# A change to a kernel

A Trainium2 kernel in raw Bass. Each change is traced through the code before it is run; then its result is given, and at the end why.

## The inputs

From the reference program:

~~~python
kernel_name = 'mk_gps_d2_gnn_r8_85b6b7'
~~~

The reference program's inputs, by name, type and shape:

~~~text
x: float32 [1250, 768]
src: int32 [20000]
dst: int32 [20000]
L0_gnn_W: float32 [768, 768]
L0_gnn_b: float32 [768]
L0_mix_proj: float32 [256, 64]
L0_mix_ln1_g: float32 [768]
L0_mix_ln1_b: float32 [768]
L0_mix_ln2_g: float32 [768]
L0_mix_ln2_b: float32 [768]
L0_mix_W1: float32 [768, 384]
L0_mix_b1: float32 [384]
L0_mix_W2: float32 [384, 768]
L0_mix_b2: float32 [768]
L0_ffn_router_w: float32 [8, 768]
L0_ffn_w_fc: float32 [8, 768, 384]
L0_ffn_b_fc: float32 [8, 384]
L0_ffn_w_proj: float32 [8, 384, 768]
L0_ffn_b_proj: float32 [8, 768]
L1_gnn_W1: float32 [768, 256]
L1_gnn_a_src1: float32 [4, 64]
L1_gnn_a_dst1: float32 [4, 64]
L1_gnn_b1: float32 [256]
L1_gnn_W2: float32 [256, 256]
L1_gnn_a_src2: float32 [1, 256]
L1_gnn_a_dst2: float32 [1, 256]
L1_gnn_b2: float32 [256]
L1_gnn_Wm1: float32 [256, 256]
L1_gnn_bm1: float32 [256]
L1_gnn_Wm2: float32 [256, 768]
L1_gnn_bm2: float32 [768]
L1_mix_w_qkv: float32 [768, 2304]
L1_mix_w_proj: float32 [768, 768]
L1_mix_ln_in_g: float32 [768]
L1_mix_ln_in_b: float32 [768]
L1_mix_ln_out_g: float32 [768]
L1_mix_ln_out_b: float32 [768]
L1_ffn_Wg: float32 [768, 4]
L1_ffn_bg: float32 [4]
L1_ffn_W1: float32 [4, 768, 384]
L1_ffn_b1: float32 [4, 384]
L1_ffn_W2: float32 [4, 384, 768]
L1_ffn_b2: float32 [4, 768]
~~~

## The kernel

This version passes the check below. Parts that the changes do not touch are left out, as marked.

~~~python
from contextlib import ExitStack
import concourse.bass as bass
from concourse import mybir
F32 = mybir.dt.float32
BF16 = mybir.dt.bfloat16
F16 = mybir.dt.float16
I32 = mybir.dt.int32
U32 = mybir.dt.uint32
U16 = mybir.dt.uint16
ALU = mybir.AluOpType
ACT = mybir.ActivationFunctionType
AX = mybir.AxisListType
N, D = 1250, 768
PT = 125
NT = N // PT
KD = D // 128
HALF = D // 2
# ... lines 18 to 28 left out
KF = F0 // 128
HID, HEADS1 = 256, 4
# ... lines 31 to 158 left out
def halves(ap):
    return ap.rearrange("p (a n) -> p a n", a=2)
# ... lines 161 to 202 left out
def ffn_and_counts(nc, k, a):
    split, iotas, zeroed, looped, hot, counted, kept, added, totalled, degreed, rooted = (
        k.sem(f"count_{s}") for s in ("split", "iota", "zeroed", "looped", "hot", "counted", "kept", "added", "totalled",
                                      "degreed", "rooted"))
    stats, aggregated, deviation, inverse, normal, turned, stored = (
        k.sem(f"ln2_{s}") for s in ("stats", "aggr", "std", "rstd", "normal", "turned", "stored"))
# ... lines 209 to 212 left out
    with ExitStack() as ctx:
        sb = lambda n, sh, d=F32: ctx.enter_context(nc.sbuf_tensor(n, sh, d))
        A, B, G = sb("ffn0_w1", [128, KD, F0]), sb("ffn0_w2", [128, KF, D]), sb("ffn0_h", [128, KF, N])
        ba, bb, gb, gc = sb("ffn0_b1", [128, KF]), sb("ffn0_b2", [PT, D]), sb("gcn_b", [PT, D]), sb("ln2_gc", [128, 2, KD])
        st, mv = sb("ln2_st", [PT, NT, 2, 6]), sb("ln2_mv", [PT, NT, 2])
        std, rstd, H = sb("ln2_sd", [PT, NT]), sb("ln2_rs", [PT, NT]), sb("ln2_H", [PT, 3, D])
# ... lines 219 to 223 left out
        root, half = sb("gcn_root", [PT, NT]), NT // 2
        bank = lambda p, n: k.PS[0:PT, 4 + p % 4, 0:n]
        with nc.Block() as block:
            @block.sync
            def _(sp):
# ... lines 229 to 232 left out
                sp.dma_start(A[:], chunks_of(a["L0_mix_W1"])).then_inc(weights, 16)
# ... lines 234 to 243 left out
            def _(pe):
# ... lines 245 to 258 left out
                def turn(t):
                    pe.wait_ge(normal, t + 1)
                    if t >= 1:
                        pe.wait_ge(stored, t)
                    for c in range(KD):
                        mm = pe.transpose(k.PS[:, c // 3, (c % 3) * PT:(c % 3 + 1) * PT],
                                          H[:, t % 3, c * 128:(c + 1) * 128], k.ident[0:PT, 0:PT])
                    mm.then_inc(turned, 1)
                def up(i):
                    (lo, n), f = CHUNKS[i // KF], i % KF
                    pe.wait_ge(stored, (lo + n) // PT)
# ... lines 270 to 307 left out
            def _(act):
# ... lines 309 to 315 left out
                def fold(t):
                    act.wait_ge(turned, t + 1)
# ... lines 318 to 321 left out
                    ins.then_inc(stored, 1)
# ... lines 323 to 331 left out
                def deviate(i):
                    tiles = slice(half * i, half * (i + 1))
                    act.wait_ge(aggregated, half * (i + 1))
# ... lines 335 to 360 left out
                act.activation(root[:], k.PS[0:PT, 4, 0:NT], ACT.Sqrt).then_inc(rooted, 1)
            @block.vector
            def _(dve):
# ... lines 364 to 377 left out
                def normalise(t):
                    if t >= 3:
                        dve.wait_ge(turned, t - 2)
                    dve.tensor_scalar(H[:, t % 3, :], k.XN[:, t, :], mv[:, t, 0:1], rstd[:, t:t + 1],
                                      ALU.subtract, ALU.mult).then_inc(normal, 1)
# ... lines 383 to 386 left out
                def take(t):
                    dve.wait_ge(out, t + 1)
                    dve.wait_ge(rested, t + 1)
                    dve.tensor_tensor(halves(k.X[:, t, :]), pair_bank(k, t), halves(k.X[:, t, :]), ALU.add).then_inc(taken, 1)
# ... lines 391 to 400 left out
                def measure(i):
                    for t in range(half * i, half * (i + 1)):
                        for h in range(2):
                            dve.bn_stats(st[:, t, h, :], k.XN[:, t, h * HALF:(h + 1) * HALF]).then_inc(stats, 1)
                    dve.wait_ge(stats, 2 * half * (i + 1))
                    for t in range(half * i, half * (i + 1)):
                        dve.bn_aggr(mv[:, t, :], st[:, t, :, :]).then_inc(aggregated, 1)
                def invert(i):
                    tiles = slice(half * i, half * (i + 1))
                    dve.wait_ge(aggregated, half * (i + 1))
                    dve.wait_ge(deviation, i + 1)
                    dve.reciprocal(rstd[:, tiles], std[:, tiles]).then_inc(inverse, 1)
# ... lines 413 to 468 left out
                dve.wait_ge(rooted, 1)
                dve.reciprocal(k.dinv[:], root[:]).then_inc(rooted, 1)
# ... lines 471 to 473 left out
def opening(nc, k, a):
    stats, aggregated, root0, root1, small, normal, turned, stored = (
        k.sem(f"ln0_{s}") for s in ("stats", "aggr", "root0", "root1", "small", "normal", "turned", "stored"))
    weights, made, taken = (k.sem(f"features_{s}") for s in ("weights", "made", "taken"))
    kept = [k.sem(f"features_kept{i}") for i in range(2)]
    folds, affine, gained, rows, plain, squared, summed, ones = (
        k.sem(f"heads_{s}") for s in ("folds", "affine", "gained", "rows", "plain", "squared", "summed", "ones"))
    loaded, proj_turned, copied = (k.sem(f"proj_{s}") for s in ("loaded", "turned", "copied"))
    k.edges_placed = k.lasting_sem("edges_placed")
    with ExitStack() as ctx:
# ... lines 484 to 491 left out
        pair = lambda t: k.PS[0:PT, 2 + 2 * (t % 2):4 + 2 * (t % 2), 0:HALF]
        with nc.Block() as block:
# ... lines 494 to 517 left out
            def _(pe):
                def features(t):
                    if t == 0:
                        pe.wait_ge(weights, 16)
                    pe.wait_ge(stored, t + 1)
# ... lines 523 to 529 left out
                for t in range(NT):
                    pe.wait_ge(normal, t + 1)
                    if t >= 1:
                        pe.wait_ge(stored, t)
# ... lines 534 to 536 left out
                    mm.then_inc(turned, 1)
# ... lines 538 to 549 left out
            def _(act):
                def take(t):
# ... lines 552 to 554 left out
                    act.activation(halves(HS[:, t % 4, :]), pair(t), ACT.Copy, scale=std1[:, t:t + 1]).then_inc(taken, 1)
                act.wait_ge(aggregated, NT)
                act.activation(col(std0[:]), mv[:, :, 1:2], ACT.Sqrt, bias=k.ln_eps[0:PT, :]).then_inc(root0, 1)
                act.wait_ge(small, 3)
# ... lines 559 to 561 left out
                for t in range(NT):
                    act.wait_ge(turned, t + 1)
# ... lines 564 to 571 left out
                    ins.then_inc(stored, 1)
                    if t >= 1:
                        take(t - 1)
                    for i in SQUARES.get(t, ()):
# ... lines 576 to 578 left out
                        act.activation(by_head(squares[:, i % 2, :]), k.HV[:, i, :, 0:DH0], ACT.Square).then_inc(squared, 1)
                take(NT - 1)
            @block.vector
            def _(dve):
# ... lines 583 to 588 left out
                def plain_rows(t):
                    dve.wait_ge(turned, t + 1)
# ... lines 591 to 593 left out
                def sums(t):
                    dve.wait_ge(squared, t + 1)
                    dve.tensor_reduce(k.DG[:, t, :], by_head(squares[:, t % 2, :]), AX.X, ALU.add).then_inc(summed, 1)
                for t in range(NT):
                    if t % 2 == 0:
                        dve.wait_ge(k.x_loaded[t // 2], BOTH)
                    for h in range(2):
                        dve.bn_stats(st[:, t, h, :], k.X[:, t, h * HALF:(h + 1) * HALF]).then_inc(stats, 1)
                dve.wait_ge(stats, 2 * NT)
                for t in range(NT):
                    dve.bn_aggr(mv[:, t, :], st[:, t, :, :]).then_inc(aggregated, 1)
                link = Chain(dve, small)
                dve.wait_ge(aggregated, NT)
# ... lines 607 to 613 left out
                for t in range(NT):
                    dve.tensor_scalar(k.XN[:, t, :], k.X[:, t, :], mv[:, t, 0:1], r01[:, t:t + 1],
                                      ALU.subtract, ALU.mult).then_inc(normal, 1)
                edges.vector(dve)
                dve.wait_ge(normal, NT)
# ... lines 619 to 640 left out
def gcn(nc, k, a, load_more, route):
# ... lines 642 to 644 left out
    with ExitStack() as ctx:
        block_of = ctx.enter_context(nc.sbuf_tensor("gcn_block", [PT, 2, NT, PT], F32))
        with nc.Block() as block:
# ... lines 648 to 701 left out
            def _(dve):
# ... lines 703 to 706 left out
                for t in range(NT):
                    dve.wait_ge(summed, t + 1)
                    dve.scalar_tensor_tensor(out=halves(k.X[:, t, :]), in0=pair_bank(k, t), scalar=dinv[:, t:t + 1],
                                             in1=halves(k.X[:, t, :]), op0=ALU.mult, op1=ALU.add).then_inc(added, 1)
# ... lines 711 to 718 left out
def favor(nc, k, a, background=None):
# ... lines 720 to 723 left out
    with ExitStack() as ctx:
# ... lines 725 to 729 left out
        RM, NB, SK, pk, g1, NK = (sb("fav_RM", [PT, 2, NT]), sb("fav_NB", [PT, 2, NT]), sb("fav_SK", [PT, NT]),
# ... lines 731 to 737 left out
        with nc.Block() as block:
# ... lines 739 to 749 left out
            def _(pe):
                def turn_q(h, j, g):
# ... lines 752 to 757 left out
                    mm.then_inc(s["turned"], 1)
# ... lines 759 to 779 left out
                def quad(h0, first, last):
                    for j in range(4):
# ... lines 782 to 785 left out
                        for g in range(G5):
# ... lines 787 to 789 left out
                            if g == 0:
                                pe.wait_ge(s["top"], h + 1)
                                pe.matmul(k.PS[0:PT, 7, 128:129], k.ones[0:1, 0:PT], g1[:], start=True, stop=True)\
# ... lines 793 to 839 left out
            def _(act):
# ... lines 841 to 858 left out
                def quad(h0, pair0, first, last):
                    for j in range(4):
                        h = h0 + j
                        before = not (first and j == 0)
                        if j % 2 == 0 and not (last and j == 2):
                            act.activation(htp[:, (j // 2 + 1) % 2, :], k.FT[:, bass.ds(pair0 + (j // 2 + 1), 1), :]
                                           .rearrange("p o n -> p (o n)"), ACT.Copy).then_inc(s["copied"], 1)
                        for g in range(G5):
                            if not (last and j == 3):
                                exps(h + 1, (j + 1) % 4, g)
                            act.wait_ge(s["turned"], G5 * h + (g + 1))
# ... lines 870 to 881 left out
                act.activation(htp[:, 0, :], k.FT[:, 0, :], ACT.Copy).then_inc(s["copied"], 1)
# ... lines 883 to 891 left out
            def _(dve):
# ... lines 893 to 905 left out
                def finish(h):
                    dve.wait_ge(s["num"], h + 1)
                    dve.reciprocal(RD[:].rearrange("p (b c o) -> p b c o", b=2, o=1), NUM[:, :, :, DH0:DH0 + 1])\
# ... lines 909 to 916 left out
                def quad(h0, first, last):
                    for j in range(4):
                        h = h0 + j
                        dve.wait_ge(s["peakT"], h + 1)
                        dve.reduce_max(g1[:], k.PS[0:1, 7, 0:PT], AX.X).then_inc(s["top"], 1)
                        for g in range(G5):
                            if not (last and j == 3):
# ... lines 924 to 947 left out
class Mlp:
    def __init__(self, nc, k, name, w1, b1, func, w2, b2, src, chunks, hidden, ctx):
        sb = lambda n, sh: ctx.enter_context(nc.sbuf_tensor(f"{name}_{n}", sh, F32))
        self.k, self.weights, self.func, self.src, self.chunks = k, (w1, b1, w2, b2), func, src, chunks
        self.loaded, self.made, self.stored, self.out, self.added, self.rested = (
            k.sem(f"{name}_{s}") for s in ("loaded", "hidden", "stored", "out", "added", "rested"))
        self.outs = hidden // 128
        self.A, self.B = sb("w1", [128, chunks, hidden]), sb("w2", [128, self.outs, D])
        self.ba, self.bb, self.G = sb("b1", [128, self.outs]), sb("b2", [PT, D]), sb("h", [128, self.outs, N])
    def load(self, sp):
        w1, b1, w2, b2 = self.weights
        sp.dma_start(self.A[:], chunks_of(w1)).then_inc(self.loaded, 16)
# ... lines 960 to 964 left out
    def up(self, pe):
        pe.wait_ge(self.loaded, 48 + BOTH)
        for i in range(self.outs * len(CHUNKS)):
            (lo, n), f = CHUNKS[i // self.outs], i % self.outs
            if i >= 2:
                pe.wait_ge(self.stored, i - 1)
            for c in range(self.chunks):
                mm = pe.matmul(self.k.PS[:, 2 + i % 2, 0:n], self.A[:, c, f * 128:(f + 1) * 128],
                               self.src[:, c, lo:lo + n], start=(c == 0), stop=(c == self.chunks - 1))
            mm.then_inc(self.made, 1)
    def scalar(self, act):
        act.wait_ge(self.loaded, 48 + BOTH)
        for i in range(self.outs * len(CHUNKS)):
            (lo, n), f = CHUNKS[i // self.outs], i % self.outs
            act.wait_ge(self.made, i + 1)
            act.activation(self.G[:, f, lo:lo + n], self.k.PS[:, 2 + i % 2, 0:n], self.func,
                           bias=self.ba[:, f:f + 1]).then_inc(self.stored, 1)
    def down(self, pe, t):
        if t == 0:
            pe.wait_ge(self.stored, self.outs * len(CHUNKS))
        if t >= 2:
            pe.wait_ge(self.added, t - 1)
        for h in range(2):
            for c in range(self.outs):
                mm = pe.matmul(self.k.PS[0:PT, 2 * (t % 2) + h, 0:HALF], self.G[:, c, t * PT:(t + 1) * PT],
                               self.B[:, c, h * HALF:(h + 1) * HALF], start=(c == 0), stop=(c == self.outs - 1))
        mm.then_inc(self.out, 1)
    def vector(self, dve, t):
# ... lines 993 to 999 left out
        dve.tensor_tensor(halves(k.X[:, t, :]), pair_bank(k, t), halves(k.X[:, t, :]), ALU.add).then_inc(self.added, 1)
        dve.wait_ge(self.added, t + 1)
class RowRouter:
    TURN, SCORE = 4, 6
    def __init__(self, nc, k, name, gate, gate_bias, experts, top, transposed, ctx):
# ... lines 1005 to 1009 left out
        self.mv, self.std, self.rstd = sb("mv", [PT, NT, 2]), sb("std", [PT, NT]), sb("rstd", [PT, NT])
        self.LG, self.M8, self.I8 = sb("LG", [PT, NT, 8]), sb("M8", [PT, NT, 8]), sb("I8", [PT, NT, 8], U32)
        (self.loaded, self.gates, self.counted, self.aggregated, self.deviation, self.inverse, self.normal,
         self.turned, self.stored, self.scored, self.copied, self.back, self.padded, self.logits, self.best, self.chosen) = (
            k.sem(f"{name}_{n}") for n in ("loaded", "gates", "counted", "aggr", "std", "rstd", "normal", "turned",
                                           "stored", "scored", "copied", "back", "padded", "logits", "best", "chosen"))
# ... lines 1016 to 1024 left out
    def keep(self, sp, also=None):
        k = self.k
        for t in range(NT):
            sp.wait_ge(self.normal, t + 1)
# ... lines 1029 to 1051 left out
    def statistics(self, dve, t):
        k = self.k
        for h in range(2):
            dve.bn_stats(k.ST[:, t, h, :], k.X[:, t, h * HALF:(h + 1) * HALF]).then_inc(self.counted, 1)
        dve.wait_ge(self.counted, 2 * (t + 1))
        dve.bn_aggr(self.mv[:, t, :], k.ST[:, t, :, :]).then_inc(self.aggregated, 1)
    def root(self, act, t):
        act.wait_ge(self.aggregated, t + 1)
        act.activation(self.std[:, t:t + 1], self.mv[:, t, 1:2], ACT.Sqrt, bias=self.k.ln_eps[0:PT, :])\
            .then_inc(self.deviation, 1)
    def normalise(self, dve, t):
        dve.wait_ge(self.deviation, t + 1)
        dve.reciprocal(self.rstd[:, t:t + 1], self.std[:, t:t + 1]).then_inc(self.inverse, 1)
        dve.wait_ge(self.inverse, t + 1)
        if t >= 2:
            dve.wait_ge(self.turned, t - 1)
            dve.wait_ge(self.kept[t % 2], BOTH * (t // 2))
        dve.tensor_scalar(self.Z[:, t % 2, :], self.k.X[:, t, :], self.mv[:, t, 0:1], self.rstd[:, t:t + 1],
                          ALU.subtract, ALU.mult).then_inc(self.normal, 1)
    def turn(self, pe, t):
        k = self.k
        pe.wait_ge(self.normal, t + 1)
        if t:
            pe.wait_ge(self.stored, t)
        for c in range(KD):
            mm = pe.transpose(k.PS[:, self.TURN + c // 3, (c % 3) * PT:(c % 3 + 1) * PT],
                              self.Z[:, t % 2, c * 128:(c + 1) * 128], k.ident[0:PT, 0:PT])
        mm.then_inc(self.turned, 1)
    def store(self, act, t):
        k = self.k
        act.wait_ge(self.turned, t + 1)
        if t >= 2:
            act.wait_ge(self.scored, t - 1)
        act.activation(self.F[:, t % 2].rearrange("p (a b) n -> p a b n", a=2),
                       k.PS[:, self.TURN:self.TURN + 2, 0:3 * PT].rearrange("p a (b n) -> p a b n", b=3),
                       ACT.Copy).then_inc(self.stored, 1)
    def score(self, pe, t):
# ... lines 1089 to 1091 left out
        pe.wait_ge(self.stored, t + 1)
# ... lines 1093 to 1132 left out
class Bins:
    def __init__(self, nc, k, name, ids, columns, bins, group, groups, POS, BG, bank, ctx):
# ... lines 1135 to 1139 left out
        self.most = -(-columns * PT // group)
# ... lines 1141 to 1143 left out
        self.more, self.late, self.place, self.bg = (sb("more", [PT, bins, self.most]), sb("late", [PT, groups, bins]),
                                                     sb("place", [PT, columns]), sb("bg", [PT, groups]))
# ... lines 1146 to 1164 left out
    def put(self, dve):
        k, columns, bins, group, most, link = self.k, self.columns, self.bins, self.group, self.most, self.link
        hot, scan, zero, base, ng, cum, off = self.hot, self.scan, self.zero, self.base, self.ng, self.cum, self.off
        more, place, POS = self.more, self.place, self.POS
        before, tot = self.sums[:, 0, :], self.sums[:, 1, :]
# ... lines 1170 to 1173 left out
        link(dve.tensor_scalar(more[:], k.iota[:, 0:most].rearrange("p (o j) -> p o j", o=1)
                               .to_broadcast([PT, bins, most]), float(group), None, ALU.mult))
        link(dve.tensor_tensor(more[:], tot.rearrange("p (b o) -> p b o", o=1)
                               .to_broadcast([PT, bins, most]), more[:], ALU.is_gt))
# ... lines 1178 to 1185 left out
        link(dve.tensor_reduce(place[:], scan[:].rearrange("p b c -> p c b"), AX.X, ALU.add))
        if POS is not None:
            dve.tensor_copy(POS, place[:]).then_inc(self.positioned, 1)
# ... lines 1189 to 1204 left out
class SlotList:
    READY = 3
    def __init__(self, k, name, place, columns, groups, top, LT, TG, bank, hot, room):
        self.k, self.place, self.columns, self.groups, self.top = k, place, columns, groups, top
# ... lines 1209 to 1218 left out
    def vector(self, dve):
        k, columns, groups, top = self.k, self.columns, self.groups, self.top
        past, own, value, hot, pos = self.past, self.own, self.value, self.hot, self.place
# ... lines 1222 to 1266 left out
def experts_mlp(nc, k, name, b1, w2, b2, experts, top, W1, w1_loaded, W2, w2_loaded, out):
# ... lines 1268 to 1270 left out
    LT, TG, BU, BG = k.LT[:, 0:groups], k.TG[:, 0:groups], k.BU[:, 0:groups], k.BG[:, 0:groups]
# ... lines 1272 to 1279 left out
    with ExitStack() as ctx:
# ... lines 1281 to 1290 left out
        place = Bins(nc, k, f"{name}_bin", ids[:].rearrange("p j t -> p (j t)"), columns, experts, PT, groups, None, BG,
                     7, ctx)
        slots = SlotList(k, f"{name}_slot", place.place[:], columns, groups, top, LT, TG, 7,
                         first[0:PT, 0:columns * PT // 2].bitcast(BF16).rearrange("p (c n) -> p c n", n=PT), second)
        with nc.Block() as block:
# ... lines 1296 to 1347 left out
            def _(pe):
# ... lines 1349 to 1375 left out
                def down(g, j, e):
# ... lines 1377 to 1381 left out
                    for h in range(2):
                        for c in range(KF):
                            mm = pe.matmul(k.PS[0:PT, 5 + h, 0:HALF], GT[:, c, :],
                                           W2[:, bass.ds(e, 1), c, h * HALF:(h + 1) * HALF].rearrange("p o n -> p (o n)"),
# ... lines 1386 to 1395 left out
                place.tensor(pe)
# ... lines 1397 to 1443 left out
            def _(dve):
# ... lines 1445 to 1448 left out
                place.vector(dve)
                slots.vector(dve)
                place.owners(dve)
                dve.tensor_scalar(BU, place.bg[:], float(experts - 1), None, ALU.min).then_inc(slots.ready, 1)
# ... lines 1453 to 1464 left out
                def rows(g, j):
                    turn = lambda per: per * (g // 2) if isinstance(g, int) else (per // 2) * (g - j % 2)
                    dve.wait_ge(s["y"], g + 1)
                    if not (isinstance(g, int) and g < 2):
                        dve.wait_ge(placed[j % 2], turn(16))
                    dve.wait_ge(biased[j % 2], turn(16) + 16)
                    summed = dve.tensor_tensor(halves(Y[:, j % 2, :]), k.PS[0:PT, 5:7, 0:HALF], halves(BR[:, j % 2, :]),
                                               ALU.add)
                    summed.then_inc(s["yb" if top == 1 else "ys"], 1)
                    if top == 1:
                        dve.wait_ge(s["yb"], g + 1)
                        dve.wait_ge(fetched[j % 2], turn(16) + 16)
# ... lines 1477 to 1486 left out
def front(nc, k, a, hx, AS8, RUN, W, kvS, W2, GT):
# ... lines 1488 to 1490 left out
    heads, width = HEADS1, HID // HEADS1
# ... lines 1492 to 1495 left out
    stats, aggregated, root4, root5, small, normal, turned, stored, dotted = (
        k.sem(f"front_{n}") for n in ("stats", "aggr", "root4", "root5", "small", "normal", "turned", "stored", "dotted"))
    features, kept, one, absents, run = (k.sem(f"front_{n}") for n in ("features", "kept", "one", "absent", "run"))
    keys, squared, copied, rooted, inverse, values, multiplied, summed = (
        k.sem(f"front_{n}") for n in ("keys", "squared", "copied", "rooted", "inverse", "values", "multiplied", "summed"))
    k.query_weights = k.lasting_sem("query_weights")
    w0, w1 = k.weight[:, 0, :], k.weight[:, 1, :]
    with ExitStack() as ctx:
# ... lines 1504 to 1508 left out
        mv, std4, std5, r4, v5, r45, ss, rn = sb("mv", [PT, NT, 2]), *(
            sb(n, [PT, NT]) for n in ("std4", "std5", "r4", "v5", "r45", "ss", "rn"))
# ... lines 1511 to 1514 left out
        with nc.Block() as block:
# ... lines 1516 to 1541 left out
            def _(pe):
                def turn(t):
                    pe.wait_ge(normal, t + 1)
                    if t >= 1:
                        pe.wait_ge(stored, t)
                    for c in range(KD):
                        mm = pe.transpose(k.PS[:, c // 3, (c % 3) * PT:(c % 3 + 1) * PT],
                                          Z[:, t % 2, c * 128:(c + 1) * 128], k.ident[0:PT, 0:PT])
                    mm.then_inc(turned, 1)
                def rows(t, weights, bank, ready):
                    for h in range(2):
                        for c in range(KD):
                            mm = pe.matmul(k.PS[0:PT, bank + h, 0:HALF], k.FT[:, c, t * PT:(t + 1) * PT],
                                           weights[:, c, h * HALF:(h + 1) * HALF], start=(c == 0), stop=(c == KD - 1))
                    mm.then_inc(ready, 1)
                turn(0)
                for t in range(NT):
                    pe.wait_ge(stored, t + 1)
# ... lines 1560 to 1572 left out
                    if t + 1 < NT:
                        turn(t + 1)
# ... lines 1575 to 1580 left out
            def _(act):
                def roots(t):
                    act.wait_ge(aggregated, t + 1)
                    act.activation(std4[:, t:t + 1], mv[:, t, 1:2], ACT.Sqrt, bias=k.ln_eps[0:PT, :]).then_inc(root4, 1)
                    act.wait_ge(small, 5 * t + 3)
                    act.activation(std5[:, t:t + 1], v5[:, t:t + 1], ACT.Sqrt, bias=k.ln_eps[0:PT, :]).then_inc(root5, 1)
                def store(t):
                    act.wait_ge(turned, t + 1)
                    if t >= 2:
                        act.wait_ge(features, t - 1)
                    act.activation(F[:, t % 2].rearrange("p (a b) n -> p a b n", a=2),
                                   k.PS[:, 0:2, 0:3 * PT].rearrange("p a (b n) -> p a b n", b=3), ACT.Copy)
                    for c in range(KD):
                        ins = act.activation(k.FT[:, c, t * PT:(t + 1) * PT],
                                             k.PS[:, c // 3, (c % 3) * PT:(c % 3 + 1) * PT],
                                             ACT.Identity, bias=gc[:, 1, c:c + 1], scale=gc[:, 0, c:c + 1])
                    ins.then_inc(stored, 1)
# ... lines 1598 to 1600 left out
                store(0)
                for t in range(NT):
# ... lines 1603 to 1613 left out
                    pair = k.PS[0:PT, 4:6, 0:HALF]
                    act.activation(halves(Kn[:]), pair, ACT.Square, accum_out=ss[:, t:t + 1]).then_inc(squared, 1)
                    act.wait_ge(squared, t + 1)
                    act.activation(halves(Kn[:]), pair, ACT.Copy).then_inc(copied, 1)
                    act.activation(rn[:, t:t + 1], ss[:, t:t + 1], ACT.Sqrt).then_inc(rooted, 1)
# ... lines 1619 to 1625 left out
                    if t + 1 < NT:
                        store(t + 1)
            @block.vector
            def _(dve):
                col = lambda ap, t: ap[:, t:t + 1]
                def combine(t):
# ... lines 1632 to 1638 left out
                    for h in range(2):
                        dve.bn_stats(k.ST[:, t, h, :], k.X[:, t, h * HALF:(h + 1) * HALF]).then_inc(stats, 1)
                    dve.wait_ge(stats, 2 * t + 2)
                    dve.bn_aggr(mv[:, t, :], k.ST[:, t, :, :]).then_inc(aggregated, 1)
                def normalise(t):
                    link = Chain(dve, small, 5 * t)
                    dve.wait_ge(aggregated, t + 1)
                    dve.wait_ge(root4, t + 1)
                    link(dve.reciprocal(col(r4, t), col(std4, t)))
                    link(dve.tensor_tensor(col(v5, t), mv[:, t, 1:2], col(r4, t), ALU.mult))
                    link(dve.tensor_tensor(col(v5, t), col(v5, t), col(r4, t), ALU.mult))
                    dve.wait_ge(root5, t + 1)
                    link(dve.tensor_tensor(col(r45, t), col(std4, t), col(std5, t), ALU.mult))
                    link(dve.reciprocal(col(r45, t), col(r45, t)))
                    if t >= 2:
                        dve.wait_ge(turned, t - 1)
                    dve.tensor_scalar(Z[:, t % 2, :], k.X[:, t, :], mv[:, t, 0:1], col(r45, t),
                                      ALU.subtract, ALU.mult).then_inc(normal, 1)
                def value(t):
                    link = Chain(dve, inverse, 2 * t)
                    dve.wait_ge(rooted, t + 1)
                    link(dve.tensor_scalar(col(rn, t), col(rn, t), 1e-12, None, ALU.max))
                    link(dve.reciprocal(col(rn, t), col(rn, t)))
# ... lines 1662 to 1665 left out
                    dve.scalar_tensor_tensor(out=halves(kvp if t else kvS[:]), in0=k.PS[0:PT, 6:8, 0:HALF], scalar=col(rn, t),
                                             in1=halves(Kn[:]), op0=ALU.mult, op1=ALU.mult).then_inc(multiplied, 1)
# ... lines 1668 to 1699 left out
                link(dve.reciprocal(w0, w0))
                link(dve.tensor_tensor(w1, w1, w0, ALU.mult))
                combine(0)
                normalise(0)
                columns()
                for t in range(NT):
                    if t:
                        value(t - 1)
                    if t + 1 < NT:
                        combine(t + 1)
                        normalise(t + 1)
# ... lines 1711 to 1715 left out
class Arms:
    def __init__(self, nc, k, name, heads, AS, AD, RUN, R, SB, P1, P2, ctx):
        sb = lambda n, sh: ctx.enter_context(nc.sbuf_tensor(f"{name}_{n}", sh, F32))
        self.k, self.heads, self.AS, self.AD, self.RUN, self.R, self.SB, self.P1, self.P2 = k, heads, AS, AD, RUN, R, SB, P1, P2
# ... lines 1720 to 1722 left out
        (self.run_turned, self.most, self.steps, self.both, self.rows_turned, self.row, self.written, self.raised,
         self.larger, self.weights, self.summed) = (
            k.sem(f"{name}_{n}") for n in ("run_turned", "most", "steps", "both", "rows_turned", "row", "written", "raised",
# ... lines 1726 to 1729 left out
    def turn_run(self, pe, h):
        if h >= 2:
            pe.wait_ge(self.most, h - 1)
# ... lines 1733 to 1736 left out
    def take_most(self, dve, h):
# ... lines 1738 to 1741 left out
        ins.then_inc(self.most, 1)
    def bend(self, dve):
        link = Chain(dve, self.steps)
        dve.wait_ge(self.most, self.heads)
# ... lines 1746 to 1752 left out
    def turn_rows(self, pe):
        pe.wait_ge(self.both, 2)
        pe.wait_ge(self.most, self.heads)
# ... lines 1756 to 1781 left out
    def weigh(self, dve, u, t, lo, n):
        dve.wait_ge(self.raised, u + 1)
        p = self.P1[:, u % 3, 0:n]
        dve.tensor_tensor(p, p, self.P2[:, u % 2, 0:n], ALU.max).then_inc(self.larger, 1)
# ... lines 1786 to 1798 stand in the diff
    wide_bias, made2, kept2, absents2, run2, ends, out2, tidy, row_turned, row_kept, far_made, ones = (
        k.sem(f"gat2_{n}") for n in ("bias", "made", "kept", "absent", "run", "ends", "out", "tidy", "row_turned", "row_kept",
                                     "far", "ones"))
    with ExitStack() as ctx:
        sb = lambda n, sh, d=F32: ctx.enter_context(nc.sbuf_tensor(f"attention_{n}", sh, d))
        kvB, A, gc = sb("kvB", [PT, D]), sb("rows", [PT, 2, D]), sb("gc", [128, 2, KD])
        mv, ss, std = sb("mv", [PT, NT, 2]), sb("ss", [PT, NT]), sb("std", [PT, NT])
        pool_of = sb("arms", [PT, 2 * N + NT * HID])
        SB = pool_of[:, 0:4 * N].rearrange("p (h i n) -> p h i n", h=2, i=2)
        G = pool_of[:, 2 * N:2 * N + NT * HID].rearrange("p (t d) -> p t d", t=NT)
        P1, R = sb("P1", [PT, 3, N]), sb("R", [2 * heads, N])
        P2 = RUN[0:PT, 0:2, :]
        sums, tmp = RUN[0:width + 1, 2, :], RUN[0:width, 3, :]
        absent = P1[:, 2, :].bitcast(BF16).rearrange("p (a n) -> p a n", a=2)
        bc, RD, bb, RD2, far = sb("bc", [width, heads]), sb("RD", [PT, NT]), sb("bb", [PT, HID]), sb("RD2", [PT, nt]), sb("far", [PT, 1])
# ... lines 1814 to 1820 stand in the diff
            def _(sp):
                with nc.allow_non_contiguous_dma(reason="one value per partition"):
                    for i, v in enumerate(("L1_mix_ln_out_g", "L1_mix_ln_out_b")):
                        sp.dma_start(gc[:, i, :], a[v].rearrange("(k p) -> p k", p=128)).then_inc(affine, 16)
                    sp.dma_start(bc[:], a["L1_gnn_b1"].rearrange("(h p) -> p h", p=width)).then_inc(biases, 16)
                sp.dma_start(bb[:], spread(a["L1_gnn_b2"], HID)).then_inc(wide_bias, 16)
                row = sums[width:width + 1, :].rearrange("o (p c) -> o p c", c=NT)
                g1.write_rows(sp)
                g1.load_arms(sp, 0)
                g1.load_arms(sp, 1)
                for h in range(heads):
                    if h + 2 < heads:
                        g1.load_arms(sp, h + 2)
                    if h == heads - 1:
                        sp.wait_ge(queries, NT)
# ... lines 1836 to 1845 left out
                g2.write_rows(sp)
                g2.load_arms(sp, 0)
            @block.tensor
            def _(pe):
                def query(q, h):
# ... lines 1851 to 1868 stand in the diff
                        mm = pe.transpose(k.PS[:, TURN + c // 3, (c % 3) * PT:(c % 3 + 1) * PT],
                                          A[:, q % 2, c * 128:(c + 1) * 128], k.ident[0:PT, 0:PT])
                    mm.then_inc(turned, 1)
                def unit(h, t):
                    u = h * NT + t
                    pe.wait_ge(g1.weights, u + 1)
# ... lines 1875 to 1879 left out
                    mm.then_inc(g1.summed, 1)
                def project(t, h):
                    if h == 0:
                        if t == 0:
                            pe.wait_ge(proj_weights, 16)
                            pe.wait_ge(stored, NT)
                        else:
                            pe.wait_ge(added, t)
                    for c in range(KD):
                        mm = pe.matmul(k.PS[0:PT, 6 + h, 0:HALF], k.FT[:, c, t * PT:(t + 1) * PT],
                                       W[:, c, h * HALF:(h + 1) * HALF], start=(c == 0), stop=(c == KD - 1))
                    if h:
                        mm.then_inc(projected, 1)
                for h in range(2):
                    mm = pe.matmul(k.PS[0:PT, TURN + h, 0:HALF], k.ones[0:PT, 0:PT], kvS[:, h * HALF:(h + 1) * HALF],
                                   start=True, stop=True)
                mm.then_inc(kv_turned, 1)
                g1.turn_run(pe, 0)
                pe.wait_ge(kv_kept, 1)
                g1.turn_run(pe, 1)
                query(0, 0)
                g1.turn_run(pe, 2)
                g1.turn_run(pe, 3)
                query(0, 1)
                g1.turn_rows(pe)
                query(1, 0)
                query(1, 1)
# ... lines 1907 to 1925 stand in the diff
                project(1, 0)
                project(1, 1)
                for t in range(NT):
                    if t == 0:
                        pe.wait_ge(related, heads)
                        pe.wait_ge(bare, NT)
# ... lines 1932 to 1981 left out
                                          k.ident[0:PT, 0:PT])
                    mm.then_inc(row_turned, 1)
            @block.scalar
            def _(act):
                def square(q):
# ... lines 1987 to 1996 stand in the diff
                    for c in range(KD):
                        ins = act.activation(k.FT[:, c, q * PT:(q + 1) * PT],
                                             k.PS[:, TURN + c // 3, (c % 3) * PT:(c % 3 + 1) * PT],
                                             ACT.Identity, bias=gc[:, 1, c:c + 1], scale=gc[:, 0, c:c + 1])
                    ins.then_inc(stored, 1)
                def take(h):
                    act.wait_ge(g1.summed, NT * (h + 1))
                    if h:
                        act.wait_ge(normed, h)
                    for b, (lo, n) in enumerate(CHUNKS):
                        ins = act.activation(sums[:, lo:lo + n], ACC[:, b, 0:n], ACT.Copy)
                    ins.then_inc(taken, 1)
                def finish(h):
                    act.wait_ge(normed, h + 1)
# ... lines 2011 to 2024 stand in the diff
                        g1.exps(act, u, h, t, 0, N)
                        if t == 1 and h:
# ... lines 2027 to 2040 stand in the diff
                finish(heads - 1)
                for t in range(NT):
                    if t == 0:
                        act.wait_ge(far_made, 1)
                    if t >= 2:
# ... lines 2046 to 2053 left out
                for t in range(NT):
                    act.wait_ge(row_turned, t + 1)
                    act.activation(GT[:, :, t * PT:(t + 1) * PT],
                                   k.PS[:, 6 + t % 2, 0:2 * PT].rearrange("p (c n) -> p c n", c=2), ACT.Copy).then_inc(row_kept, 1)
            @block.vector
# ... lines 2059 to 2065 stand in the diff
                        dve.bn_stats(k.ST[:, q, h, :], A[:, q % 2, h * HALF:(h + 1) * HALF]).then_inc(stats, 1)
                    dve.wait_ge(stats, 2 * q + 2)
# ... lines 2068 to 2075 stand in the diff
                def invert(h):
                    dve.wait_ge(cols, 16 * (h + 1))
                    dve.tensor_scalar(RD[:], RD[:], 1e-16, None, ALU.add).then_inc(inverted, 1)
                    dve.wait_ge(inverted, 2 * h + 1)
                    dve.reciprocal(RD[:], RD[:]).then_inc(inverted, 1)
# ... lines 2081 to 2083 left out
                def add(t):
                    dve.wait_ge(projected, t + 1)
                    dve.tensor_tensor(halves(k.X[:, t, :]), last, halves(k.X[:, t, :]), ALU.add).then_inc(added, 1)
# ... lines 2087 to 2096 left out
                def finish(q):
# ... lines 2098 to 2102 left out
                    link(dve.reciprocal(RD2[:], RD2[:]))
# ... lines 2104 to 2109 left out
                dve.wait_ge(kv_turned, 1)
                dve.tensor_copy(halves(kvB[:]), k.PS[0:PT, TURN:TURN + 2, 0:HALF]).then_inc(kv_kept, 1)
                dve.wait_ge(kv_kept, 1)
                for h in range(heads):
                    g1.take_most(dve, h)
# ... lines 2115 to 2126 stand in the diff
                        g1.weigh(dve, u, t, 0, N)
                        if t == 4 and h:
# ... lines 2129 to 2138 stand in the diff
                add(1)
                dve.wait_ge(g1.summed, heads * NT)
                dve.memset(hx2[:, :, HID:HID + 1], 1.0).then_inc(ones, 1)
                for t in range(NT):
                    peak(t)
# ... lines 2144 to 2167 left out
def experts_layer(nc, k, name, experts, top, b1, w2, b2, W1, w1_loaded, out):
    with nc.sbuf_tensor(f"{name}_W2", [128, experts, KF, D], F32) as W2:
        experts_mlp(nc, k, name, b1, w2, b2, experts, top, W1, w1_loaded, W2, k.sem(f"{name}_w2_loaded"), out)
    k.recycle()
def program(nc, a, out):
    with ExitStack() as ctx:
# ... lines 2174 to 2176 left out
        k.PS = ctx.enter_context(nc.psum_tensor("PS", [128, 8, 512], F32))
# ... lines 2178 to 2184 left out
        k.iota8, k.before = k.iota[:, 0:8], sb("before", [PT, PT])
# ... lines 2186 to 2198 left out
        rows, counts, last = ExitStack(), ExitStack(), ExitStack()
        with ExitStack() as ce:
# ... lines 2201 to 2204 left out
            with ExitStack() as c1:
                k.FT = c1.enter_context(nc.sbuf_tensor("FT_layer0", [128, KD, N], F32))
# ... lines 2207 to 2226 left out
        with nc.sbuf_tensor("GT", [128, 2, N], F32) as GT:
            with ExitStack() as c1:
                tile = lambda n, sh, d=F32: c1.enter_context(nc.sbuf_tensor(n, sh, d))
                k.FT, k.CT = tile("FT_layer1", [128, KD, N]), tile("CTb", [PT, NT, N], U16)
                hx, AS8 = tile("hx", [PT, NT, HEADS1, HID // HEADS1 + 1]), tile("AS8", [PT, NT, 2 * HEADS1])
                RUN, W = tile("RUN", [128, HEADS1, N]), tile("mixer_W", [128, KD, D])
# ... lines 2233 to 2236 left out
            with ExitStack() as c1:
# ... lines 2238 to 2240 left out
                W1, w1_loaded = first_weights(last, "moe1", EXP1, "right")
# ... lines 2242 to 2244 left out
        with last:
            experts_layer(nc, k, "moe1", EXP1, 1, a["L1_ffn_b1"], a["L1_ffn_W2"], a["L1_ffn_b2"], W1, w1_loaded, out)
def kernel(**inputs):
# ... lines 2248 to 2262 left out
    Kit.arm_rows = {n: nc.dram_tensor(f"{n}_rows", (2 * h, N), F32, kind="Internal").ap() for n, h in (("arms1", HEADS1), ("arms2", 1))}
    Kit.inverse_rows = nc.dram_tensor("inverse_rows", (HEADS1, N), F32, kind="Internal").ap()
    Kit.counts = nc.dram_tensor("counts", (PT, NT, N), U16, kind="Internal").ap()
# ... lines 2266 to 2268 left out
~~~

## The check

Each version is built for the chip and then run in the instruction-level simulator with its race detector on. The run must end, and the outputs must be finite and agree with the reference within bounds. A version can fail by a data race, a semaphore race, a deadlock, NaN or inf, wrong values, a read of memory that it has not written, or a refusal by the build. The simulator fills memory that was never written with NaN and refuses most reads of bytes that still belong to an earlier tile. The race detector takes semaphore waits and drains, with what follows from them, as order. Queue order serves between TensorE's matmuls and transposes, except in the row-tile case below; on another engine it does not order a compute instruction's write after an earlier compute instruction's read, whatever the distance. It also counts as data races, when nothing orders them, two engines on one PSUM bank and 32-partition quadrant, reads included; two matmuls from different row tiles of one tiling mode into one bank and quadrant; and two Pool instructions in which different Q7 cores both read or both write the same 16 partitions, the cores being counted from each operand's start partition. A wait on an engine's compute instruction covers its earlier compute instructions. Most reads of SBUF or PSUM bytes last written under another tensor's name are refused, padding included.

## Change 1, to the kernel above

~~~diff
--- before.py
+++ after.py
@@ -1786,13 +1786,18 @@
         dve.wait_ge(self.larger, u + 1)
         dve.scalar_tensor_tensor(out=p, in0=p, scalar=3.0e38, in1=self.k.CT[:, t, lo:lo + n], op0=ALU.min,
                                  op1=ALU.mult).then_inc(self.weights, 1)
+QUERY_AT = tuple(12 * j + r for j in range(3) for r in (0, 2, 6, 7))
+SQUARE_AT = tuple(12 * j + r for j in range(3) for r in (5, 10))
+ROOT_AT, NORMAL_AT = tuple(12 * j + 11 for j in range(3)), tuple(12 * j + 12 for j in range(3))
+TURN_AT = tuple(12 * j + r for j in range(3) for r in (13, 14))
+STORE_AT = tuple(12 * j + r for j in range(3) for r in (15, 16) if 12 * j + r < HEADS1 * NT)
 def attention(nc, k, a, hx, AS8, RUN, W, kvS, W2, GT):
     heads, width = HEADS1, HID // HEADS1
     parts, span, nt = 2, N // 2, NT // 2
     FEATURES, PAIR, TURN = 4, 4, 6
-    kv_turned, kv_kept, queries, squared, bare, stats, aggregated, small, rooted, normal, turned, stored = (
+    kv_turned, kv_kept, queries, squared, bare, stats, aggregated, small, rooted, upturned, normal, turned, stored = (
         k.sem(f"query_{n}") for n in ("kv_turned", "kv_kept", "made", "squared", "bare", "stats", "aggr", "small", "rooted",
-                                      "normal", "turned", "stored"))
+                                      "upturned", "normal", "turned", "stored"))
     affine, proj_weights, projected, added = (k.sem(f"proj_{n}") for n in ("affine", "weights", "made", "added"))
     biases, taken, cols, inverted, rows, opened, normed, related = (
         k.sem(f"gat1_{n}") for n in ("biases", "taken", "cols", "inverted", "rows", "opened", "normed", "related"))
@@ -1814,7 +1819,8 @@
         g1 = Arms(nc, k, "arms1", heads, AS8[:, :, 0:heads], AS8[:, :, heads:2 * heads], RUN, R, SB, P1, P2, ctx)
         AS2, hx2 = sb("AS2", [PT, NT, 2]), hx[:].rearrange("p t h d -> p t (h d)")[:, :, 0:HID + 1]
         g2 = Arms(nc, k, "arms2", 1, AS2[:, :, 0:1], AS2[:, :, 1:2], RUN, R, SB, P1, P2, ctx)
-        pair, last = k.PS[0:PT, PAIR:PAIR + 2, 0:HALF], k.PS[0:PT, 6:8, 0:HALF]
+        place = lambda q: TURN if q == 1 else PAIR
+        pair, last = lambda q: k.PS[0:PT, place(q):place(q) + 2, 0:HALF], k.PS[0:PT, 6:8, 0:HALF]
         ACC = k.PS[0:width + 1, 0:3, :]
         with nc.Block() as block:
             @block.sync
@@ -1851,18 +1857,20 @@
                     if h == 0:
                         if q == 0:
                             pe.wait_ge(k.query_weights, 16)
+                        elif q == 1:
+                            pe.wait_ge(g1.most, heads)
                         else:
-                            pe.wait_ge(squared, q)
-                            pe.wait_ge(bare, q)
+                            pe.wait_ge(squared, q if q > 2 else 1)
+                            pe.wait_ge(bare, q if q > 2 else 1)
                     for c in range(KD):
-                        mm = pe.matmul(k.PS[0:PT, PAIR + h, 0:HALF], k.FT[:, c, q * PT:(q + 1) * PT],
+                        mm = pe.matmul(k.PS[0:PT, place(q) + h, 0:HALF], k.FT[:, c, q * PT:(q + 1) * PT],
                                        W[:, c, h * HALF:(h + 1) * HALF], start=(c == 0), stop=(c == KD - 1))
                     if h:
                         mm.then_inc(queries, 1)
                 def turn(q):
                     pe.wait_ge(normal, q + 1)
                     if q == 0:
-                        pe.wait_ge(kv_kept, 1)
+                        pe.wait_ge(bare, 2)
                     else:
                         pe.wait_ge(stored, q)
                     for c in range(KD):
@@ -1907,19 +1915,20 @@
                 query(2, 0)
                 query(2, 1)
                 turn(0)
+                query(3, 0)
+                turn(1)
+                query(3, 1)
                 pe.wait_ge(g1.row, 3)
                 for h in range(heads):
                     for t in range(NT):
                         u = h * NT + t
                         unit(h, t)
-                        if u in (0, 1):
-                            turn(1 + u)
-                        if u % 5 == 2 and u < 35:
-                            query(3 + u // 5, 0)
-                        if u % 5 == 4 and u < 35:
-                            query(3 + u // 5, 1)
-                        if u % 5 == 3 and u >= 8:
-                            turn(3 + (u - 8) // 5)
+                        if u in (2, 3):
+                            turn(u)
+                        if u in QUERY_AT:
+                            query(4 + QUERY_AT.index(u) // 2, QUERY_AT.index(u) % 2)
+                        if u in TURN_AT:
+                            turn(4 + TURN_AT.index(u))
                 project(0, 0)
                 project(0, 1)
                 pe.wait_ge(taken, heads)
@@ -1987,10 +1996,10 @@
                     act.wait_ge(queries, q + 1)
                     if q >= 2:
                         act.wait_ge(turned, q - 1)
-                    act.activation(halves(A[:, q % 2, :]), pair, ACT.Square, accum_out=ss[:, q:q + 1]).then_inc(squared, 1)
+                    act.activation(halves(A[:, q % 2, :]), pair(q), ACT.Square, accum_out=ss[:, q:q + 1]).then_inc(squared, 1)
                 def root(q):
                     act.wait_ge(aggregated, q + 1)
-                    act.wait_ge(small, 2 * q + 1)
+                    act.wait_ge(small, q + 1)
                     act.activation(std[:, q:q + 1], mv[:, q, 1:2], ACT.Sqrt, bias=ss[:, q:q + 1]).then_inc(rooted, 1)
                 def store(q):
                     act.wait_ge(turned, q + 1)
@@ -2011,14 +2020,14 @@
                     at = width * (h % 2)
                     act.activation(GT[at:at + width, h // 2, :], tmp, ACT.Relu, bias=bc[:, h:h + 1]).then_inc(related, 1)
                 square(0)
+                square(1)
                 root(0)
-                square(1)
                 root(1)
-                square(2)
-                root(2)
                 act.wait_ge(affine, 32)
                 act.wait_ge(biases, 16)
                 store(0)
+                square(2)
+                store(1)
                 for h in range(heads):
                     for t in range(NT):
                         u = h * NT + t
@@ -2027,14 +2036,20 @@
                             take(h - 1)
                             if h >= 2:
                                 finish(h - 2)
-                        if u in (2, 3):
-                            store(u - 1)
-                        if u % 5 == 1 and u >= 6:
-                            square(3 + (u - 6) // 5)
-                        if u % 5 == 2 and u >= 7:
-                            root(3 + (u - 7) // 5)
-                        if u % 5 == 0 and u >= 10:
-                            store(3 + (u - 10) // 5)
+                        if u == 0:
+                            square(3)
+                        if u == 1:
+                            root(2)
+                            root(3)
+                        if u in (4, 5):
+                            store(u - 2)
+                        if u in SQUARE_AT:
+                            square(4 + SQUARE_AT.index(u))
+                        if u in ROOT_AT:
+                            root(4 + 2 * ROOT_AT.index(u))
+                            root(5 + 2 * ROOT_AT.index(u))
+                        if u in STORE_AT:
+                            store(4 + STORE_AT.index(u))
                 take(heads - 1)
                 store(NT - 1)
                 finish(heads - 2)
@@ -2059,7 +2074,7 @@
             def _(dve):
                 def bare_rows(q):
                     dve.wait_ge(squared, q + 1)
-                    dve.tensor_tensor(halves(A[:, q % 2, :]), pair, halves(kvB[:]), ALU.mult).then_inc(bare, 1)
+                    dve.tensor_tensor(halves(A[:, q % 2, :]), pair(q), halves(kvB[:]), ALU.mult).then_inc(bare, 1)
                     dve.tensor_scalar(ss[:, q:q + 1], ss[:, q:q + 1], 1e-24, LN_EPS, ALU.max, ALU.mult).then_inc(small, 1)
                     dve.wait_ge(bare, q + 1)
                     for h in range(2):
@@ -2068,8 +2083,8 @@
                     dve.bn_aggr(mv[:, q, :], k.ST[:, q, :, :]).then_inc(aggregated, 1)
                 def normalise(q):
                     dve.wait_ge(rooted, q + 1)
-                    dve.reciprocal(std[:, q:q + 1], std[:, q:q + 1]).then_inc(small, 1)
-                    dve.wait_ge(small, 2 * q + 2)
+                    dve.reciprocal(std[:, q:q + 1], std[:, q:q + 1]).then_inc(upturned, 1)
+                    dve.wait_ge(upturned, q + 1)
                     dve.wait_ge(aggregated, q + 1)
                     dve.tensor_scalar(A[:, q % 2, :], A[:, q % 2, :], mv[:, q, 0:1], std[:, q:q + 1],
                                       ALU.subtract, ALU.mult).then_inc(normal, 1)
@@ -2115,12 +2130,11 @@
                 g1.bend(dve)
                 bare_rows(0)
                 g1.take_rows(dve)
+                bare_rows(1)
                 normalise(0)
-                bare_rows(1)
                 normalise(1)
                 dve.wait_ge(turned, 1)
                 bare_rows(2)
-                normalise(2)
                 for h in range(heads):
                     for t in range(NT):
                         u = h * NT + t
@@ -2129,10 +2143,17 @@
                             invert(h - 1)
                         if t == 8 and h:
                             share(h - 1)
-                        if u % 5 == 1 and u >= 6:
-                            bare_rows(3 + (u - 6) // 5)
-                        if u % 5 == 2 and u >= 7:
-                            normalise(3 + (u - 7) // 5)
+                        if u == 0:
+                            dve.wait_ge(turned, 2)
+                            bare_rows(3)
+                        if u == 1:
+                            normalise(2)
+                            normalise(3)
+                        if u in SQUARE_AT:
+                            bare_rows(4 + SQUARE_AT.index(u))
+                        if u in NORMAL_AT:
+                            normalise(4 + 2 * NORMAL_AT.index(u))
+                            normalise(5 + 2 * NORMAL_AT.index(u))
                 invert(heads - 1)
                 add(0)
                 share(heads - 1)
~~~

### Trace

1. Hunks in order:
 - Module tuples, with NT=10 and HEADS1=4: QUERY_AT = 0,2,6,7,12,14,18,19,24,26,30,31. SQUARE_AT = 5,10,17,22,29,34. ROOT_AT = 11,23,35. NORMAL_AT = 12,24,36. TURN_AT = 13,14,25,26,37,38. STORE_AT = 15,16,27,28,39.
 - New semaphore `upturned`.
 - `place(q)` and `pair(q)`: banks 6,7 for q=1, else 4,5.
 - PE `query` and `turn(0)`: new waits.
 - PE prologue and loop: new positions.
 - ACT: `square` reads `pair(q)`, `root` waits on `small` at q+1, new order.
 - DVE: `bare_rows` reads `pair(q)`, `normalise` uses `upturned`, new order.

2. Counts. Queries: 0..3 come before the loop, then 12 halves give 4..9. Squares: 0,1,2 before, 3 at u=0, six more. Roots: 0,1, then 2,3, then three pairs. Turns: 0,1, then 2,3 at u=2,3, then 4..9. Stores: 0,1, then 2,3 at u=4,5, then 4..8 at STORE_AT (40 is filtered out), and 9 by the printed `store(NT - 1)`. Normalise: 0,1, then 2,3, then 4..9. Each index occurs once, in ascending order.

3. Python form. `pair, last = lambda q: ..., k.PS[...]` ends the lambda at the comma, so a tuple of two results. `last` stays an AP for `add`. Printed users of `pair` in attention all call it. Left-out lines could use it otherwise; none is visible.

4. Does query(1) overwrite live data in banks 6,7? The kv matmuls wrote them; DVE's copy increments `kv_kept`, and PE passes `pe.wait_ge(kv_kept, 1)` before `turn_run(pe, 1)`. `turn_run` results are consumed by `take_most`, and query(1,0) waits `g1.most` at 4. The banks of `turn_rows` are left out. If they included 6 or 7, DVE's take_rows could meet query(1). The printed `pe.wait_ge(g1.row, 3)` just before the first write of ACC, three chunks in banks 0..2, fits rows held there. This place is not fully settled by print.

5. Who frees 6,7 for turn(0)? Readers are square(1) on ACT and bare_rows(1)'s tensor_tensor on DVE, which waits `squared` 2. turn(0) waits `bare` 2, so both reads are over. ACT and DVE themselves do not overlap on the bank.

6. Banks 4,5. query(2) waits squared 1 and bare 1, the readers of q=0; q=1 lies elsewhere. query(3) waits 3 and 3, the readers of q=2. query(4) waits 4, and so on. The second half h=1 follows on PE after the first. Interleaving turn(1) between query(3,0) and query(3,1) touches 6,7 only, so the accumulation groups do not share a bank; the Trainium skill's PSUM page puts the clearing at bank × quadrant.

7. A slots. square(q) writes A[q%2] after `turned` reaches q-1, that is after turn(q-2) has read it. bare_rows(2) additionally waits turned 1 and bare_rows(3) turned 2. For q=4: ACT u=5, turned 3 from PE u=2. normalise(2) and normalise(3) use slots 0 and 1, and neither is rewritten before its turn. With pairs, squares 4 and 5 fill the two slots, normalised at 12, turned at 13,14, refilled at 17,22. Sound.

8. `small` formerly had two increments per q. Now bare_rows gives one per q, and root(q) waits q+1, exactly its own tensor_scalar on ss. The reciprocal's increment goes to `upturned`, awaited at q+1 before the tensor_scalar reads std. Both the scalar-operand read and the in-place A update have completion waits, as the Trainium skill's VectorE page requires for a same-engine read after write. mv is covered by `aggregated`.

9. Does the prologue cycle? PE: query0, turn_rows (needs bend, before bare_rows(0) on DVE), query1, query2 (bare 1), turn0 (normal 1, bare 2). ACT: square0, square1 (queries 2), root0, root1. DVE: bare0, take_rows, bare1, normalise0, normalise1. turn0 fires. ACT store0, square2 (queries 3, turned 1). DVE bare2. PE query(3,0) passes on 3/3, turn1 needs normal 2 and stored 1, both present; query(3,1). ACT store1 needs turned 2. Every wait is fed.

10. First trips. ACT u=0: exps, square(3), queries 4 and turned 2 present. DVE u=0: weigh, bare_rows(3). PE after unit 0: query(4,0), squared 4 and bare 4, no dependence on later PE work. ACT u=1 roots 2,3 need aggregated 4 from DVE u=0. DVE u=1 normalises. PE u=2: turn(2) needs normal 3, stored 2. PE u=3: turn(3) needs stored 3, which ACT issues at u=4 after exps(4). P1 slot 1 was last used by u=1, whose unit precedes turn(3). No cycle.

11. Middle trips. A head change makes unit(10) presumably depend on take(0), which ACT issues at u=11. Could square(5) at ACT u=10 need PE past 10? It needs queries 6 (PE u=7) and turned 4 (u=3). At u=11 take precedes the roots, which need aggregated 6 from DVE u=10. DVE u=12 needs rooted 6. PE 13 needs normal 5 and stored 4; PE 14 turn(5) needs stored 5, ACT u=15, whose exps reuses slot 0 of u=12. ACT 17 square(6) needs queries 7 from PE 14. ACT 22 needs queries 8 from PE 19, ACT 29 queries 9 from PE 26.

12. Last trips. ACT 34 square(9): queries 10 (PE 31), turned 8 (PE 26). ROOT 35, NORMAL 36, TURN 37,38; turn(9) needs stored 9 from ACT u=39, slot 0 of unit 36 free. take(3) needs summed 40, and PE unit 39 needs no store(9). project waits stored 10 after that. SP waits queries 10, reached at u=31, before W is reloaded.

13. FT: store(q) rewrites tile q only after turn(q), which PE issues after query(q) has read it, and `turned` completes both. RUN rows 0,1 as P2 are first written by exps after store(0), whose `turned` wait covers the earlier turn_run reads.

14. Weighing: no printed fault. The riskiest new access is query(1) writing banks 6,7, closed by `pe.wait_ge(g1.most, heads)` and, on leaving, by `pe.wait_ge(bare, 2)`. The residue is the hidden bank choice of `turn_rows` and one further semaphore. A pass is the likely outcome.

Verdict before the run: it passes the check (chance of passing: 88 in 100).

### Result

The version passed the check. It also gave the right result on a Trainium2 chip.

## Why change 1 passed

A near version failed with a data race:

~~~text
RaceCondition: Single-core race (core 0)
READ(attention_std) without proper synchronization with prior op WRITE(attention_std) which is DVE instruction #1451, but this READ is only synchronized with DVE instructions through #1449.
Prior Instruction I-11130 : DVE Reciprocal wait:S[query_rooted]>=1 out=[dt.float32@attention_std_set:[[10, 125], [1, 1]]] in=[dt.float32@attention_std_set:[[10, 125], [1, 1]]]  update:S[query_small]++1
[cut]
~~~

From that version to this one:

~~~diff
--- before.py
+++ after.py
@@ -1796,7 +1796,7 @@
     parts, span, nt = 2, N // 2, NT // 2
     FEATURES, PAIR, TURN = 4, 4, 6
-    kv_turned, kv_kept, queries, squared, bare, stats, aggregated, small, rooted, normal, turned, stored = (
+    kv_turned, kv_kept, queries, squared, bare, stats, aggregated, small, rooted, upturned, normal, turned, stored = (
         k.sem(f"query_{n}") for n in ("kv_turned", "kv_kept", "made", "squared", "bare", "stats", "aggr", "small", "rooted",
-                                      "normal", "turned", "stored"))
+                                      "upturned", "normal", "turned", "stored"))
     affine, proj_weights, projected, added = (k.sem(f"proj_{n}") for n in ("affine", "weights", "made", "added"))
     biases, taken, cols, inverted, rows, opened, normed, related = (
@@ -2000,5 +2000,5 @@
                 def root(q):
                     act.wait_ge(aggregated, q + 1)
-                    act.wait_ge(small, 2 * q + 1)
+                    act.wait_ge(small, q + 1)
                     act.activation(std[:, q:q + 1], mv[:, q, 1:2], ACT.Sqrt, bias=ss[:, q:q + 1]).then_inc(rooted, 1)
                 def store(q):
@@ -2084,6 +2084,6 @@
                 def normalise(q):
                     dve.wait_ge(rooted, q + 1)
-                    dve.reciprocal(std[:, q:q + 1], std[:, q:q + 1]).then_inc(small, 1)
-                    dve.wait_ge(small, 2 * q + 2)
+                    dve.reciprocal(std[:, q:q + 1], std[:, q:q + 1]).then_inc(upturned, 1)
+                    dve.wait_ge(upturned, q + 1)
                     dve.wait_ge(aggregated, q + 1)
                     dve.tensor_scalar(A[:, q % 2, :], A[:, q % 2, :], mv[:, q, 0:1], std[:, q:q + 1],
~~~

The most fragile place is `normalise`, where a reciprocal writes `std` and the next VectorE instruction reads it as a per-partition scalar. The change issues `bare_rows(1)` before `normalise(0)`.

In the near version both `bare_rows` and the reciprocal incremented `small`. When `normalise(0)` began, `bare_rows(0)` and `bare_rows(1)` had already brought it to 2. The wait `small, 2 * q + 2` asks for 2 at q=0, so it passed without the reciprocal, whose increment would be the third.

The message prints that reciprocal, with `S[query_rooted]>=1` and `S[query_small]++1`, and a read of `attention_std` synchronised only through #1449, not #1451. The reader is not named; it is likely the `tensor_scalar` of `normalise(0)`. By the same count, `normalise(2)` would find `small` at 6, its threshold (that pair is not in the message).

Here the reciprocal alone increments `upturned`, and `dve.wait_ge(upturned, q + 1)` can be met only by reciprocals 0 to q. `small` now counts only `bare_rows`, so `root` waits for q+1.

The rule, from the Trainium skill's VectorE page, is that program order does not make a same-engine read after write safe. The alternating order of the earlier kernel, bare then normalise for each q, made 2q+2 exact there.

The trace in hindsight. Step 8 decided it: it gives `upturned` to the reciprocal, leaves one `small` increment per q, and cites the same-engine rule. It did not work out that the old threshold 2 would already be met by two `bare_rows`, which is what the near run shows. Step 4 rested on the left-out banks of `turn_rows`, step 9 on the left-out increments of `both`, and step 3 on unseen users of `pair`. The pass settles all three for the simulator: no bank conflict, no deadlock and no broken use of `pair` was reported. Step 14 named `query(1)` on banks 6 and 7 as the riskiest access; the near run points to `std` instead.

To carry over. When a change reorders two helpers that increment one semaphore, recount what that semaphore holds just before each wait; if other increments already meet the threshold, the awaited write is not covered, even on the same VectorE queue.
